# A change to a kernel

A Trainium2 kernel in raw Bass. Each change is traced through the code before it is run; then its result is given, and at the end why.

## The inputs

From the reference program:

~~~python
kernel_name = 'mk_macaron_d2_jaxref_r8_3c898a'
~~~

The reference program's inputs, by name, type and shape:

~~~text
L0_attn_x: float32 [4, 512, 128]
L0_attn_W_in: float32 [128, 512]
L0_attn_dw_kernel: float32 [4, 256]
L0_attn_pw_kernel: float32 [256, 256]
L0_attn_conv_bias: float32 [256]
L0_attn_W_x: float32 [256, 24]
L0_attn_W_dt: float32 [8, 256]
L0_attn_b_dt: float32 [256]
L0_attn_A_log: float32 [256, 8]
L0_attn_D: float32 [256]
L0_attn_W_out: float32 [256, 128]
L0_ffn_W_router: float32 [8, 128]
L0_ffn_W_gate: float32 [8, 512, 128]
L0_ffn_W_up: float32 [8, 512, 128]
L0_ffn_W_down: float32 [8, 128, 512]
L1_attn_Wq: float32 [128, 128]
L1_attn_bq: float32 [128]
L1_attn_Wk: float32 [128, 128]
L1_attn_bk: float32 [128]
L1_attn_Wv: float32 [128, 128]
L1_attn_bv: float32 [128]
L1_attn_Wo: float32 [128, 128]
L1_attn_bo: float32 [128]
L1_ffn_W_exp: float32 [128, 512]
L1_ffn_b_exp: float32 [512]
L1_ffn_up_weights: float32 [9, 256, 2, 2]
L1_ffn_up_bias: float32 [512]
L1_ffn_down_weights: float32 [9, 256, 2, 2]
L1_ffn_W_con: float32 [512, 128]
L1_ffn_b_con: float32 [128]
L1_ffn_down_bias: float32 [128]
~~~

## The kernel

This version passes the check below. Parts that the changes do not touch are left out, as marked.

~~~python
from contextlib import ExitStack
import concourse.bass as bass
from concourse import mybir
STAGES = 6
P = 128
ALU = mybir.AluOpType
ACT = mybir.ActivationFunctionType
AX = mybir.AxisListType
F32 = mybir.dt.float32
BF16 = mybir.dt.bfloat16
I32 = mybir.dt.int32
def macaron_kernel(nc, t, out):
    TOK, D = t["x"].shape
    NT = TOK // P
    NB = 4
    TPB = NT // NB
    L = TPB * P
    E = t["w_router"].shape[1]
    F = t["w_gate"].shape[2]
    FC = F // P
# ... lines 21 to 27 left out
    STG = t["up_w"].shape[0]
    NH = 16
    HD = D // NH
    GH = 4
    NG = NH // GH
    SEG = [0, 512, 1024, 896]
    PTW = 1280
    EPS = 1e-5
    CT = NT + 1
    NST = 2 * NT + E - 1
# ... lines 38 to 44 stand in the diff
            return ctx.enter_context(nc.sbuf_tensor(name, shape, dt))
        def sem(name):
            return ctx.enter_context(nc.semaphore(name))
        ps = ctx.enter_context(nc.psum_tensor("ps", [P, 8, 512], F32))
        def bank(k):
            return ps[:, k, :]
        x = sb("x", [P, NT, D])
        xn = sb("xn", [P, NB, TPB, D])
        xnT = sb("xnT", [P, TOK])
# ... lines 54 to 58 left out
        ident = sb("ident", [P, P])
# ... lines 60 to 68 stand in the diff
        first4 = sb("first4", [P, E, TPB])
        steps = sb("steps", [P, E, CT - 1])
        tnum = sb("tnum", [1, NST + 3, E])
        before = sb("before", [P, P])
# ... lines 73 to 97 left out
        ve2 = sb("ve2", [P, NB + 1])
# ... lines 99 to 103 left out
            def take(self, count, pattern=None, **k):
                a = ar[:, self.at:self.at + count]
                self.at += count
                assert self.at <= ARENA, self.at
                return a.rearrange(pattern, **k) if pattern else a
# ... lines 109 to 112 left out
        xg = m.take(2 * D, "p (b f) -> p b f", b=2)
# ... lines 114 to 164 left out
        wq = a.take(4 * D, "p (w d) -> p w d", w=4)
        wv = a.take(D)
        wo = a.take(D)
        cs = a.take(2 * L, "p (w l) -> p w l", w=2)
        t1 = a.take(L)
# ... lines 170 to 187 stand in the diff
        qk_dram = nc.dram_tensor("qk_parts", [NB, 3, 2, P, L], BF16, kind="Internal").ap()
        xs_dram = nc.dram_tensor("slot_rows", [(SPARE + 1) * P, D], F32, kind="Internal").ap()
        ys_dram = nc.dram_tensor("slot_results", [NST * P, D], F32, kind="Internal").ap()
        m_dram = nc.dram_tensor("row_maxima", [NB, NH, L], BF16, kind="Internal").ap()
        x_loaded = sem("x_loaded")
        const_loaded = sem("const_loaded")
        moe_loaded = sem("moe_loaded")
# ... lines 195 to 202 left out
        xn_turned = sem("xn_turned")
        xnT_ready = sem("xnT_ready")
# ... lines 205 to 261 left out
        ff_o_used = sem("ff_o_used")
# ... lines 263 to 268 stand in the diff
        parts_stored = sem("parts_stored")
        qk_loaded = sem("qk_loaded")
        v_ready = sem("v_ready")
        max_psum = sem("max_psum")
        max_used = sem("max_used")
        m_turned = sem("m_turned")
        m_copied = sem("m_copied")
        m_stored = sem("m_stored")
        m_loaded = sem("m_loaded")
        s_psum = sem("s_psum")
        p_ready = sem("p_ready")
        pv_psum = sem("pv_psum")
        o_copied = sem("o_copied")
        o_turned = sem("o_turned")
        on_ready = sem("on_ready")
        on_turned = sem("on_turned")
        onT_ready = sem("onT_ready")
        ao_psum = sem("ao_psum")
        ao_used = sem("ao_used")
        x_done = sem("x_done")
# ... lines 289 to 297 stand in the diff
            sp.dma_start(x[:, :, :], x_tiles).then_inc(x_loaded, 16)
            for dst, src in ((ident[:, :], t["ident"]), (wr[:, :], t["w_router"]), (r8[:, :], t["rank8"]),
# ... lines 300 to 308 stand in the diff
                     (bqk[:, :], t["bqk"]), (abr[:, 0, :], t["bv"]), (abr[:, 1, :], t["bo"]),
                     (va_[:, 0, :], t["w_exp"]), (va_[0:1, 1, :], t["b_exp"])]
            for dst, src in small:
                sp.dma_start(dst, src).then_inc(small_loaded, 16)
            def moe(u):
                def load(j, q):
                    r = sp.value_load(tabs[0:1, 1, bass.ds(j, 1)], min_val=0, max_val=SPARE)
                    sp.dma_start(xg[:, q, :], xs_dram[bass.ds(r * P, P), :]).then_inc(xg_loaded[q], 16)
                def store(j, q):
                    sp.dma_start(ys_dram[bass.ds(j * P, P), :], yt[:, q, :]).then_inc(y_stored[q], 16)
                t0, n0 = u * (NST + 1), u * NST
# ... lines 320 to 338 left out
            if STAGES > 1:
                sp.wait_ge(combined, NB)
                sp.wait_ge(fly_turned, 1)
                for dst, src in ((pwt, t["pw"]), (wxT, t["wxT"]), (wz, t["wz"]), (wout, t["w_out"]),
                                 (wx3, t["w_x3"]), (self_[0:96], t["sel"])):
                    sp.dma_start(dst, src).then_inc(scan_loaded, 16)
            if STAGES > 2:
                moe(1)
            if STAGES > 4:
                sp.wait_ge(ff_o_used, NB)
# ... lines 349 to 372 stand in the diff
                             x[:, TPB * b:TPB * (b + 1), :]).then_inc(out_stored, 16)
            sp.wait_ge(out_stored, 16 * NB)
        @block.gpsimd
        def _(pool):
            chain = [0]
            def link(ins):
                chain[0] += 1
                ins.then_inc(pool_chain, 1)
                pool.wait_ge(pool_chain, chain[0])
            def ln_rstd(n):
                pool.wait_ge(ln_stats_ready, n + 1)
                link(nc.gpsimd.tensor_scalar(ve[:, :], mv[:, n % 2, :, 1], EPS, None, ALU.add))
                nc.gpsimd.tensor_tensor(rs[:, n % 2, :], ve[:, :], mhalf[:, :], ALU.pow).then_inc(ln_rstd_ready, 1)
# ... lines 386 to 398 left out
            def gather(u):
                pool.wait_ge(y_stored[0], 16 * (ST0 * (u + 1) + 1))
                pool.wait_ge(y_stored[1], 16 * (ST1 * (u + 1) + 1))
                for g in range(NB):
                    if NB * u + g >= 2:
                        pool.wait_ge(combined, NB * u + g - 1)
                    for k in range(2):
                        for i in range(TPB):
                            nc.gpsimd.indirect_dma_start(
                                yg[:, g % 2, k, i, :], None, ys_dram[:, :],
# ... lines 409 to 414 stand in the diff
                w = bw[:, k % 2, :].rearrange("p (n s o i) -> p n s o i", n=nb, s=strd, o=2)
                for q in range(parts):
                    np_ = P if q == 0 else 1
                    a_ = src[0:np_, q, :].rearrange("p (n o s) -> p n o s", n=nb, o=2)
# ... lines 419 to 426 left out
            def load_stage(k):
                src = t["up_w"][k] if k < STG else t["down_w"][2 * STG - 1 - k]
                pool.dma_start(bw[:, k % 2, :], src.partition_broadcast(P)).then_inc(bw_loaded[k % 2], 16)
            def fly(k0, parts, up):
                load_stage(k0)
                load_stage(k0 + 1)
                src, dst = va_, vb_
                for k in range(k0, k0 + STG):
# ... lines 435 to 437 left out
                    src, dst = dst, src
# ... lines 439 to 443 left out
            for g in range(NB):
                ln_rstd(g)
                scatter(0, g)
            pad(0)
            pool.wait_ge(small_loaded, 16 * 14)
# ... lines 449 to 456 stand in the diff
                    scatter(1, g)
                pad(1)
                pool.dma_start(va_[:, 0, :], t["w_conT"]).then_inc(wcon_loaded, 16)
                pool.wait_ge(wcon_loaded, 16)
# ... lines 461 to 473 stand in the diff
                return nc.tensor.matmul(o, l, r, start=first, stop=last)
            def turn(n):
                pe.wait_ge(xn_ready, n + 1)
                if n >= 1:
                    pe.wait_ge(xnT_ready, n)
                for k in range(TPB):
                    ins = nc.tensor.transpose(ps[:, 7, k * P:(k + 1) * P], xn[:, n % NB, k, :], ident[:, :])
                ins.then_inc(xn_turned, 1)
# ... lines 482 to 550 left out
            def scan(n0):
                pe.wait_ge(scan_loaded, 16 * 6)
                pe.wait_ge(scan_vec_ready, 1)
                for k in range(TAPS):
                    for c in range(C2):
                        ins = mm(ps[:, k // 2, (k % 2) * DI:(k % 2 + 1) * DI], wxs[:, k, c, :], pwt[:, c, :],
                                 first=(c == 0), last=(c == C2 - 1))
                ins.then_inc(cw_psum, 1)
# ... lines 559 to 565 stand in the diff
                        pe.wait_ge(scan_used, b)
# ... lines 567 to 572 left out
                    for c in range(C2):
                        mm(bank(2 + c), wz[:, c * P:(c + 1) * P], xb_).then_inc(z_psum, 1)
# ... lines 575 to 609 left out
                    for k in range(TPB):
                        for c in range(C2):
                            ins = mm(ps[:, 6, k * P:(k + 1) * P], yz[:, c, k * P:(k + 1) * P], wout[:, c, :],
# ... lines 613 to 620 stand in the diff
                    for c in range(HC):
                        if n * HC + c >= 2:
                            pe.wait_ge(ff_g_ready, n * HC + c - 1)
                        mm(bank(c % 2), wup[:, c * P:(c + 1) * P], xnT[:, b * L:(b + 1) * L]).then_inc(ff_h_psum, 1)
                    if n >= 2:
                        pe.wait_ge(ff_o_used, n - 1)
                    pe.wait_ge(ff_g_ready, n * HC + HC)
                    for k in range(TPB):
                        o_ = ps[:, 2 + b % 2, k * P:(k + 1) * P]
                        mm(o_, ones[0:1, :], ffbr[0:1, 2, :], True, False)
# ... lines 631 to 717 stand in the diff
            for g in range(NB):
                pre(0, g, 0)
# ... lines 720 to 725 stand in the diff
                    pre(1, g, 2 * NB)
# ... lines 727 to 732 stand in the diff
            if STAGES > 5:
                ffn(1, 5 * NB)
        @block.scalar
        def _(act):
            chain = [0]
            def link(ins):
                chain[0] += 1
                ins.then_inc(act_chain, 1)
                act.wait_ge(act_chain, chain[0])
            def take_turned(n, g):
                act.wait_ge(xn_turned, n + 1)
                nc.scalar.copy(xnT[:, g * L:(g + 1) * L], bank(7)).then_inc(xnT_ready, 1)
            def moe(u, n0):
# ... lines 746 to 754 left out
                def tile(j, q):
                    act.wait_ge(gate_ready, j + (n1 + 1))
                    nc.scalar.activation(sil[:, q, :], bank(q), ACT.Silu).then_inc(sil_ready, 1)
                    copy_x(j + 1, 1 - q)
                    act.wait_ge(h_turned, j + (n1 + 1))
                    nc.scalar.copy(hT[:, q, :], bank(4)).then_inc(hT_ready, 1)
# ... lines 761 to 765 left out
            def scan(n0):
                act.wait_ge(cw_psum, 1)
# ... lines 768 to 774 stand in the diff
                        act.wait_ge(xc_psum, 2 * b + c + 1)
                        nc.scalar.activation(xc[:, c, :], bank(c), ACT.Silu,
                                             bias=cbias[:, c:c + 1]).then_inc(xc_ready, 1)
                    for c in range(C2):
                        act.wait_ge(z_psum, 2 * b + c + 1)
                        nc.scalar.activation(sz[:, c, :], bank(2 + c), ACT.Silu).then_inc(sz_ready, 1)
                    act.wait_ge(xd_psum, b + 1)
                    nc.scalar.copy(xdf[0:R, :], ps[0:R, 6, :]).then_inc(xd_act, 1)
                    nc.scalar.copy(hib[0:96, :], ps[0:96, 6, :]).then_inc(xd_act, 1)
                    nc.scalar.copy(xsb[0:32, :], ps[0:32, 6, :]).then_inc(xd_act, 1)
                    act.wait_ge(xd_vec, 2 * b + 1)
                    nc.scalar.copy(mib[0:96, :], r1[0:96, :]).then_inc(xd_act, 1)
# ... lines 787 to 797 left out
                    for j in range(NS // 2):
                        for c in range(C2):
                            act.wait_ge(delta_ready, 2 * b + c + 1)
                            for n in (2 * j, 2 * j + 1):
                                ins = nc.scalar.activation(dA[:, c, n, 1:L], dl[:, c, 1:L], ACT.Exp,
# ... lines 803 to 810 stand in the diff
                        act.wait_ge(ff_h_psum, n * HC + c + 1)
                        if n >= 2:
# ... lines 813 to 850 stand in the diff
            if STAGES > 5:
                ffn(1, 5 * NB)
        @block.vector
        def _(dve):
            chain = [0]
            v = nc.vector
            def link(ins):
                chain[0] += 1
                ins.then_inc(vec_chain, 1)
                dve.wait_ge(vec_chain, chain[0])
            def norm(n, g):
                q = n % 2
                for k in range(TPB):
                    ins = v.bn_stats(st[:, q, k, :], x[:, TPB * g + k, :])
                link(ins)
                for k in range(TPB):
# ... lines 867 to 874 stand in the diff
                ins.then_inc(xn_ready, 1)
            def wide(a, n=E):
                return a.unsqueeze(2).to_broadcast([P, TPB, n])
            def pick(k, scores):
# ... lines 879 to 942 left out
            def moe(u, n0):
# ... lines 944 to 964 left out
                for g in range(NB):
                    dve.wait_ge(yg_loaded[g % 2], 16 * 2 * TPB * (2 * u + g // 2 + 1))
                    for k in range(2):
                        for i in range(TPB):
                            xi = x[:, TPB * g + i, :]
                            ins = v.scalar_tensor_tensor(xi, yg[:, g % 2, k, i, :],
                                                         gates[:, k, TPB * g + i:TPB * g + i + 1], xi,
                                                         ALU.mult, ALU.add)
                        if k == 0:
# ... lines 974 to 979 stand in the diff
                v.tensor_tensor(ffbr[:, 2, :], ffbr[:, 0, :], ffbr[:, 1, :], ALU.add)
                v.tensor_tensor(bup[:, :], ps[:, 7, 0:HC], ubias[:, :], ALU.add).then_inc(ffn_w_ready, 1)
            def fly_down():
                dve.wait_ge(fly_turned, 2)
                v.tensor_copy(wdn[:, :, :].rearrange("p c d -> p (c d)"), bank(7)).then_inc(ffn_w_ready, 1)
            def scan(n0):
# ... lines 986 to 988 left out
                for k in range(TAPS):
                    for c in range(C2):
                        ins = v.tensor_scalar(wxs[:, k, c, :], wxT[:, c, :], dwc[:, c, k:k + 1], None, ALU.mult)
                ins.then_inc(scan_vec_ready, 1)
                for c in range(C2):
                    v.tensor_scalar(diagD[:, c, :], ident[:, :], dcol[:, c:c + 1], None, ALU.mult)
# ... lines 995 to 1001 stand in the diff
                    dve.wait_ge(xd_act, 4 * b + 4)
                    v.tensor_tensor(r2[0:96, :], r1[0:96, :], mib[0:96, :], ALU.subtract).then_inc(xd_vec, 1)
                    for c in range(C2):
                        dve.wait_ge(sp_ready, 2 * b + c + 1)
                        v.scalar_tensor_tensor(dl[:, c, :], xb, 0.0, lb, ALU.max, ALU.add).then_inc(delta_ready, 1)
# ... lines 1007 to 1009 left out
                    for j in range(NS // 2):
# ... lines 1011 to 1022 left out
                        for c in range(C2):
                            v.tensor_tensor(hs[:, c, js, :], hs[:, c, js, :], ps[:, 4:6, :],
                                            ALU.mult).then_inc(hc_ready, 1)
                    dve.wait_ge(ysum_ready, b + 1)
                    dve.wait_ge(sz_ready, 2 * b + 2)
                    for c in range(C2):
                        v.tensor_tensor(yz[:, c, :], sz[:, c, :], bank(c), ALU.mult).then_inc(yz_ready, 1)
                    dve.wait_ge(o_psum, b + 1)
                    xg = x[:, TPB * b:TPB * (b + 1), :].rearrange("p k d -> p (k d)")
# ... lines 1032 to 1094 stand in the diff
            v.tensor_copy(before_b[:, :], before[:, :])
            v.tensor_copy(ident_b[:, :], ident[:, :]).then_inc(ident_ready, 1)
            v.memset(ve2[:, NB:NB + 1], 0.0).then_inc(y_ready, 1)
# ... lines 1098 to 1118 left out
def kernel(**inputs):
# ... lines 1120 to 1126 left out
    L, E, D = 512, 8, 128
# ... lines 1128 to 1185 left out
    for name, a in arrays.items():
        a = np.ascontiguousarray(a, dtype=f32)
        maps["in_" + name] = a
        aps[name] = nc.dram_tensor("in_" + name, a.shape, F32, kind="ExternalInput").ap()
# ... lines 1190 to 1192 left out
    aps["ones_row"] = nc.dram_tensor("in_ones_row", a.shape, BF16, kind="ExternalInput").ap()
# ... lines 1194 to 1197 left out
~~~

## The check

Each version is built for the chip and then run in the instruction-level simulator with its race detector on. The run must end, and the outputs must be finite and agree with the reference within bounds. A version can fail by a data race, a semaphore race, a deadlock, NaN or inf, wrong values, a read of memory that it has not written, or a refusal by the build. The simulator fills memory that was never written with NaN and refuses most reads of bytes that still belong to an earlier tile.

## Change 1, to the kernel above

~~~diff
--- before.py
+++ after.py
@@ -38,7 +38,8 @@
     LD0, LD1 = NST // 2 + 2, NST // 2 + 1
     ST0, ST1 = NST // 2 + 1, NST // 2
     SPARE = E * CT
-    KR = 72
+    KP = 6 * HD
+    KR = KP + 1
     assert D == P and L == 512 and TAPS == 4 and NS == 8 and R == 8
     with ExitStack() as ctx:
         def sb(name, shape, dt=F32):
@@ -60,9 +61,10 @@
         ident_b = sb("ident_b", [P, P], BF16)
         ones = sb("ones", [P, P])
         wr = sb("wr", [P, E])
-        wg = sb("wg", [P, E, F])
-        wu = sb("wu", [P, E, F])
-        wd = sb("wd", [P, E, FC, D])
+        wbig = sb("wbig", [P, 3 * E * F])
+        wg = wbig[:, 0:E * F].rearrange("p (e f) -> p e f", e=E)
+        wu = wbig[:, E * F:2 * E * F].rearrange("p (e f) -> p e f", e=E)
+        wd = wbig[:, 2 * E * F:3 * E * F].rearrange("p (e c d) -> p e c d", e=E, c=FC)
         r8 = sb("r8", [P, E])
         base8 = sb("base8", [P, E])
         lane = sb("lane", [P, E])
@@ -170,18 +172,19 @@
         t2 = a.take(L)
         qk = a.take(2 * L, "p (w l) -> p w l", w=2)
         q1 = a.take(2 * L, "p (w l) -> p w l", w=2)
-        spl = a.take(3 * L, "p f -> p f").bitcast(BF16).rearrange("p (j w l) -> p j w l", j=3, w=2)
-        qs = a.take(NH * L // 2).bitcast(BF16).rearrange("p (h l) -> p h l", h=NH)
-        ks = a.take(NH * L // 2).bitcast(BF16).rearrange("p (h l) -> p h l", h=NH)
-        va = a.take(TPB * NH * 32, "p (k h e) -> p k h e", k=TPB, h=NH)
-        pt = a.take(GH * PTW, "p (h f) -> p h f", h=GH)
+        qs = a.take(NH * L).bitcast(BF16).rearrange("p (b h l) -> p b h l", b=2, h=NH)
+        ks = a.take(NH * L).bitcast(BF16).rearrange("p (b h l) -> p b h l", b=2, h=NH)
+        va = a.take(2 * TPB * NH * 32, "p (b k h e) -> p b k h e", b=2, k=TPB, h=NH)
         ob = a.take(L)
         on = a.take(TPB * D, "p (k e) -> p k e", k=TPB)
-        onT = a.take(L)
         nm = a.take(TPB * NH // 2).bitcast(BF16).rearrange("p (k h) -> p k h", k=TPB)
         mTs = a.take(L // 2).bitcast(BF16)
         rden = a.take(TPB * GH, "p (k j) -> p k j", k=TPB)
         maskf = a.take(2 * P, "p (w d) -> p w d", w=2)
+        pt = wbig[:, 0:2 * GH * PTW].rearrange("p (b h f) -> p b h f", b=2, h=GH)
+        rest = 2 * GH * PTW
+        spl = wbig[:, rest:rest + 3 * L].bitcast(BF16).rearrange("p (j w l) -> p j w l", j=3, w=2)
+        onT = wbig[:, rest + 3 * L:rest + 4 * L]
         maskb = sb("maskb", [P, 2, P], BF16)
         bqk = sb("bqk", [P, 4])
         abr = sb("abr", [1, 2, D])
@@ -263,6 +266,7 @@
         att_loaded = sem("att_loaded")
         att_const = sem("att_const")
         qkv_psum = sem("qkv_psum")
+        qkv_used = sem("qkv_used")
         rope_ready = sem("rope_ready")
         part_act = sem("part_act")
         part_vec = sem("part_vec")
@@ -289,9 +293,12 @@
         out_stored = sem("out_stored")
         x_tiles = t["x"].rearrange("(i p) d -> p i d", p=P)
         out_tiles = out.rearrange("(i p) d -> p i d", p=P)
-        NMAX = [(3, 2, 1), (2, 2, 1), (1, 4, 2), (0, 8, 4)]
-        MAXSTEPS = [(qt, h0, nh, pb) for qt, nh, pb in NMAX for h0 in range(0, NH, nh)]
+        MAXSTEPS = [(qt, h0, nh) for qt, nh in ((3, 1), (2, 1), (1, 2), (0, 4)) for h0 in range(0, NH, nh)]
         NMS = len(MAXSTEPS)
+        PER = -(-NMS // 9)
+        def max_steps(g, k):
+            place = {1: k, 2: NG + k, 3: 2 * NG + k}.get(g, -1)
+            return range(PER * place, min(PER * (place + 1), NMS)) if 0 <= place <= 8 else range(0)
         block = ctx.enter_context(nc.Block())
         @block.sync
         def _(sp):
@@ -300,9 +307,9 @@
                              (base8[:, :], t["base8"]), (lane[:, :], t["lane"]), (first4[:, :, :], t["first4"]),
                              (steps[:, :, :], t["steps"]), (tnum[:, :, :], t["tnum"]), (before[:, :], t["before"])):
                 sp.dma_start(dst, src).then_inc(const_loaded, 16)
-            sp.dma_start(wg[:, :, :], t["w_gate"]).then_inc(moe_loaded, 16)
-            sp.dma_start(wu[:, :, :], t["w_up"]).then_inc(moe_loaded, 16)
-            sp.dma_start(wd[:, :, :, :], t["w_down"]).then_inc(moe_loaded, 16)
+            sp.dma_start(wg, t["w_gate"]).then_inc(moe_loaded, 16)
+            sp.dma_start(wu, t["w_up"]).then_inc(moe_loaded, 16)
+            sp.dma_start(wd, t["w_down"]).then_inc(moe_loaded, 16)
             small = [(ubias[:, :], t["up_bias"]), (ffbr[:, 0, :], t["b_con"]), (ffbr[:, 1, :], t["down_bias"]),
                      (cbias[:, :], t["conv_bias"]), (bdt[:, :], t["b_dt"]), (dcol[:, :], t["dskip"]),
                      (dwc[:, :, :], t["dw"]), (wdt[:, :], t["w_dt"]), (a_neg[:, :, :], t["a_log"]),
@@ -349,24 +356,25 @@
                 for dst, src in ((wq, t["wq"]), (wv, t["wv"]), (wo, t["wo"]), (cs, t["cossin"]),
                                  (maskf, t["mask"])):
                     sp.dma_start(dst, src).then_inc(att_loaded, 16)
-                sp.wait_ge(att_const, 2)
-                sp.dma_start(ks[48:49, :, :], t["ones_row"]).then_inc(att_loaded, 16)
+                for q in range(2):
+                    sp.dma_start(ks[KP:KR, q, :, :], t["ones_row"]).then_inc(att_loaded, 16)
                 for b in range(NB):
+                    q = b % 2
                     sp.wait_ge(part_vec, 2 * b + 2)
                     sp.wait_ge(part_act, 2 * b + 2)
                     sp.dma_start(qk_dram[b].rearrange("j w p l -> p j w l"), spl).then_inc(parts_stored, 16)
                     sp.wait_ge(parts_stored, 16 * (b + 1))
-                    if b >= 1:
-                        sp.wait_ge(pv_psum, NG * b)
+                    if b >= 2:
+                        sp.wait_ge(s_psum, NH * (b - 1))
                     for r, (i, j) in enumerate(((0, 0), (0, 1), (1, 0), (1, 1), (0, 2), (2, 0))):
-                        sp.dma_start(qs[8 * r:8 * r + 8, :, :],
+                        sp.dma_start(qs[HD * r:HD * (r + 1), q, :, :],
                                      qk_dram[b, i, 0].rearrange("(h d) l -> d h l", d=HD)).then_inc(qk_loaded, 16)
-                        sp.dma_start(ks[8 * r:8 * r + 8, :, :],
+                        sp.dma_start(ks[HD * r:HD * (r + 1), q, :, :],
                                      qk_dram[b, j, 1].rearrange("(h d) l -> d h l", d=HD)).then_inc(qk_loaded, 16)
                     sp.wait_ge(m_copied, b + 1)
                     sp.dma_start(m_dram[b], mTs[0:NH, :]).then_inc(m_stored, 16)
                     sp.wait_ge(m_stored, 16 * (b + 1))
-                    sp.dma_start(qs[48:49, :, :], m_dram[b].unsqueeze(0)).then_inc(m_loaded, 16)
+                    sp.dma_start(qs[KP:KR, q, :, :], m_dram[b].unsqueeze(0)).then_inc(m_loaded, 16)
             for b in range(NB):
                 sp.wait_ge(x_done, b + 1)
                 sp.dma_start(out_tiles[:, TPB * b:TPB * (b + 1), :],
@@ -409,6 +417,10 @@
                                 bass.IndirectOffsetOnAxis(ap=dense[:, NT * k + TPB * g + i:NT * k + TPB * g + i + 1],
                                                           axis=0),
                             ).then_inc(yg_loaded[g % 2], 16)
+                    if STAGES > 2 * u + 1 and g >= 1:
+                        ln_rstd(NB * (2 * u + 1) + g - 1)
+                if STAGES > 2 * u + 1:
+                    ln_rstd(NB * (2 * u + 1) + NB - 1)
             def stage(k, strd, parts, src, dst, up):
                 nb = HID // (2 * strd)
                 pool.wait_ge(bw_loaded[k % 2], 16 * (k // 2 + 1))
@@ -449,8 +461,6 @@
             fly(0, 2, True)
             nc.gpsimd.tensor_copy(wup[:, :], vb_[:, 0, :]).then_inc(fly_ready, 1)
             gather(0)
-            for n in range(NB, NB * min(STAGES, 2)):
-                ln_rstd(n)
             if STAGES > 2:
                 for g in range(NB):
                     ln_rstd(2 * NB + g)
@@ -461,13 +471,11 @@
                 fly(STG, 1, False)
                 pool.sem_inc(fly_ready, 1)
                 gather(1)
-            for n in range(3 * NB, NB * STAGES):
-                if n == 4 * NB:
+            for n in range(4 * NB, NB * STAGES):
+                ln_rstd(n)
+                if n == 5 * NB - 1:
                     pool.wait_ge(ff_o_used, NB)
-                    nc.gpsimd.memset(qs[0:KR, :, :], 0.0)
-                    nc.gpsimd.memset(va[:, :, :, :], 1.0)
-                    nc.gpsimd.memset(ks[0:KR, :, :], 0.0).then_inc(att_const, 1)
-                ln_rstd(n)
+                    nc.gpsimd.memset(va, 1.0).then_inc(att_const, 1)
         @block.tensor
         def _(pe):
             def mm(o, l, r, first=True, last=True):
@@ -559,7 +567,6 @@
                 pe.wait_ge(cw_ready, 1)
                 pe.wait_ge(scan_vec_ready, 2)
                 for b in range(NB):
-                    turn(n0 + b)
                     pe.wait_ge(xnT_ready, n0 + b + 1)
                     xb_ = xnT[:, b * L:(b + 1) * L]
                     if b >= 1:
@@ -613,8 +620,6 @@
                                      first=(c == 0), last=(c == 1))
                     ins.then_inc(o_psum, 1)
             def ffn(u, n0):
-                for g in range(NB):
-                    turn(n0 + g)
                 for b in range(NB):
                     n = u * NB + b
                     pe.wait_ge(xnT_ready, n0 + b + 1)
@@ -631,87 +636,130 @@
                         for c in range(HC):
                             ins = mm(o_, gT[:, b % 2, c, k * P:(k + 1) * P], wdn[:, c, :], False, c == HC - 1)
                     ins.then_inc(ff_o_psum, 1)
+                    if u == 0 and STAGES > 4 and b >= 1:
+                        turn(n0 + NB + b - 1)
+                if u == 0 and STAGES > 4:
+                    turn(n0 + 2 * NB - 1)
             def attend(n0):
-                pe.wait_ge(att_loaded, 16 * 5)
-                for b in range(NB):
-                    turn(n0 + b)
+                def project(b):
                     pe.wait_ge(xnT_ready, n0 + b + 1)
+                    xb_ = xnT[:, b * L:(b + 1) * L]
                     if b >= 1:
-                        pe.wait_ge(ao_used, b)
-                    for w in range(4):
-                        mm(bank(w), wq[:, w, :], xnT[:, b * L:(b + 1) * L]).then_inc(qkv_psum, 1)
+                        pe.wait_ge(max_used, NMS * b)
+                    mm(bank(5), wq[:, 0, :], xb_).then_inc(qkv_psum, 1)
+                    mm(bank(6), wq[:, 1, :], xb_).then_inc(qkv_psum, 1)
+                    if b >= 1:
+                        pe.wait_ge(m_copied, b)
+                    mm(bank(7), wq[:, 2, :], xb_).then_inc(qkv_psum, 1)
+                    pe.wait_ge(qkv_used, 5 * b + 1)
+                    mm(bank(5), wq[:, 3, :], xb_).then_inc(qkv_psum, 1)
+                    pe.wait_ge(qkv_used, 5 * b + 2)
                     for k in range(TPB):
-                        o_ = ps[:, 4, k * P:(k + 1) * P]
+                        o_ = ps[:, 6, k * P:(k + 1) * P]
                         mm(o_, ones[0:1, :], abr[0:1, 0, :], True, False)
-                        ins = mm(o_, xnT[:, b * L + k * P:b * L + (k + 1) * P], wv, False, True)
+                        ins = mm(o_, xb_[:, k * P:(k + 1) * P], wv, False, True)
                     ins.then_inc(qkv_psum, 1)
-                    pe.wait_ge(v_ready, b + 1)
-                    pe.wait_ge(rope_ready, b + 1)
-                    pe.wait_ge(qk_loaded, 16 * 12 * (b + 1))
-                    pe.wait_ge(att_loaded, 16 * 6)
-                    for j, (qt, h0, nh, pb) in enumerate(MAXSTEPS):
+                def maxima(b, steps_):
+                    q = b % 2
+                    for j in steps_:
+                        qt, h0, nh = MAXSTEPS[j]
                         n = b * NMS + j
-                        if n >= 3:
-                            pe.wait_ge(max_used, n - 2)
+                        if j == 0:
+                            pe.wait_ge(qk_loaded, 16 * 12 * (b + 1))
+                            pe.wait_ge(qkv_used, 5 * b + 5)
+                        if n >= 2:
+                            pe.wait_ge(max_used, n - 1)
                         w_ = P * (qt + 1)
                         for h in range(h0, h0 + nh):
-                            k_ = 2 * (j % 3) + (h - h0) // pb
-                            c_ = ((h - h0) % pb) * w_
-                            mm(ps[:, k_, c_:c_ + w_], qs[0:48, h, qt * P:(qt + 1) * P], ks[0:48, h, 0:w_],
-                               True, False)
-                            ins = mm(ps[:, k_, c_ + qt * P:c_ + w_], ident_b[:, :], maskb[:, 0, :], False, True)
+                            c_ = (h - h0) * w_
+                            mm(ps[:, 5 + j % 2, c_:c_ + w_], qs[0:KP, q, h, qt * P:(qt + 1) * P],
+                               ks[0:KP, q, h, 0:w_], True, False)
+                            ins = mm(ps[:, 5 + j % 2, c_ + qt * P:c_ + w_], ident_b[:, :], maskb[:, 0, :],
+                                     False, True)
                         ins.then_inc(max_psum, 1)
-                    pe.wait_ge(max_used, (b + 1) * NMS)
+                def turn_max(b):
+                    pe.wait_ge(max_used, NMS * (b + 1))
+                    if b >= 2:
+                        pe.wait_ge(xnT_ready, n0 + NB + b - 1)
                     mt_ = ps[0:NH, 7, 0:L // 2].bitcast(BF16)
                     for k in range(TPB):
                         ins = nc.tensor.transpose(mt_[:, k * P:(k + 1) * P], nm[:, k, :], ident_b[:, :])
                     ins.then_inc(m_turned, 1)
-                    pe.wait_ge(m_loaded, 16 * (b + 1))
-                    def scores(h):
-                        n = b * NH + h
-                        if h >= 2:
-                            pe.wait_ge(p_ready, n - 1)
-                        s_ = ps[:, 3 * (h % 2):3 * (h % 2) + 3, :].rearrange("p k f -> p (k f)")
-                        for kt in range(TPB):
-                            w_ = L - kt * P
-                            mm(s_[:, SEG[kt]:SEG[kt] + w_], ks[0:KR, h, kt * P:(kt + 1) * P],
-                               qs[0:KR, h, kt * P:L], True, False)
-                            ins = mm(s_[:, SEG[kt]:SEG[kt] + P], ident_b[:, :], maskb[:, 1, :], False, True)
-                        ins.then_inc(s_psum, 1)
-                    def values(g):
-                        pe.wait_ge(p_ready, b * NH + GH * (g + 1))
-                        if b * NG + g >= 1:
-                            pe.wait_ge(o_copied, b * NG + g)
-                        for kt in range(TPB):
-                            w_ = L - kt * P
-                            for j in range(GH):
-                                ins = nc.tensor.matmul(ps[32 * j:32 * j + 32, 6, kt * P:L], va[:, kt, GH * g + j, :],
-                                                       pt[:, j, SEG[kt]:SEG[kt] + w_],
-                                                       start=(kt == 0), stop=(kt == TPB - 1))
+                def scores(n, k):
+                    b, q, h = n // NG, n // NG % 2, GH * (n % NG) + k
+                    if n % NG == 0 and k == 0:
+                        pe.wait_ge(m_loaded, 16 * (b + 1))
+                    if GH * n + k:
+                        pe.wait_ge(p_ready, GH * n + k)
+                    s_ = ps[:, 0:3, :].rearrange("p k f -> p (k f)")
+                    for kt in range(TPB):
+                        w_ = L - kt * P
+                        mm(s_[:, SEG[kt]:SEG[kt] + w_], ks[0:KR, q, h, kt * P:(kt + 1) * P],
+                           qs[0:KR, q, h, kt * P:L], True, False)
+                        ins = mm(s_[:, SEG[kt]:SEG[kt] + P], ident_b[:, :], maskb[:, 1, :], False, True)
+                    ins.then_inc(s_psum, 1)
+                def values(n, kt):
+                    b, q, g = n // NG, n // NG % 2, n % NG
+                    if kt == 0:
+                        pe.wait_ge(p_ready, GH * (n + 1))
+                        pe.wait_ge(v_ready, b + 1)
+                        if n >= 1:
+                            pe.wait_ge(o_copied, n)
+                    w_ = L - kt * P
+                    for j in range(GH):
+                        ins = nc.tensor.matmul(ps[32 * j:32 * j + 32, 3, kt * P:L], va[:, q, kt, GH * g + j, :],
+                                               pt[:, n % 2, j, SEG[kt]:SEG[kt] + w_],
+                                               start=(kt == 0), stop=(kt == TPB - 1))
+                    if kt == TPB - 1:
                         ins.then_inc(pv_psum, 1)
-                    def turn_o(g):
-                        n = b * NG + g
-                        pe.wait_ge(o_copied, n + 1)
-                        pe.wait_ge(on_ready, n) if g >= 1 else None
-                        for k in range(TPB):
-                            ins = nc.tensor.transpose(ps[:, 7, k * P:(k + 1) * P], ob[:, k * P:(k + 1) * P],
-                                                      ident[:, :])
-                        ins.then_inc(o_turned, 1)
-                    for g in range(NG):
-                        for h in range(GH * g, GH * g + GH):
-                            scores(h)
-                        values(g)
-                        turn_o(g)
+                def turn_o(n):
+                    pe.wait_ge(o_copied, n + 1)
+                    if n >= 1:
+                        pe.wait_ge(on_ready, n)
+                    if n // NG >= 2 or (n // NG == 1 and n % NG >= 2):
+                        pe.wait_ge(ao_used, (n - 2) // NG)
+                    for k in range(TPB):
+                        ins = nc.tensor.transpose(ps[:, 4, k * P:(k + 1) * P], ob[:, k * P:(k + 1) * P], ident[:, :])
+                    ins.then_inc(o_turned, 1)
+                def turn_on(b):
                     pe.wait_ge(on_ready, NG * (b + 1))
                     for k in range(TPB):
-                        ins = nc.tensor.transpose(ps[:, 7, k * P:(k + 1) * P], on[:, k, :], ident[:, :])
+                        ins = nc.tensor.transpose(ps[:, 4, k * P:(k + 1) * P], on[:, k, :], ident[:, :])
                     ins.then_inc(on_turned, 1)
+                def output(b):
                     pe.wait_ge(onT_ready, b + 1)
                     for k in range(TPB):
-                        o_ = ps[:, 0, k * P:(k + 1) * P]
+                        o_ = ps[:, 4, k * P:(k + 1) * P]
                         mm(o_, ones[0:1, :], abr[0:1, 1, :], True, False)
                         ins = mm(o_, onT[:, k * P:(k + 1) * P], wo, False, True)
                     ins.then_inc(ao_psum, 1)
+                pe.wait_ge(att_loaded, 16 * 7)
+                pe.wait_ge(att_const, 2)
+                project(0)
+                maxima(0, range(NMS))
+                turn_max(0)
+                for n in range(NB * NG + 3):
+                    b, g = divmod(n, NG)
+                    if g == 0 and b + 1 < NB:
+                        project(b + 1)
+                    for k in range(GH):
+                        if n < NB * NG:
+                            scores(n, k)
+                        if k == 0 and 2 <= n < NB * NG + 2:
+                            turn_o(n - 2)
+                        if b + 1 < NB:
+                            maxima(b + 1, max_steps(g, k))
+                        if 1 <= n <= NB * NG:
+                            values(n - 1, k)
+                        if g == 1 and b >= 1:
+                            if k == 1:
+                                turn_on(b - 1)
+                            if k == 3:
+                                output(b - 1)
+                        if g == 2 and b >= 1 and k == 1 and STAGES > 5:
+                            turn(n0 + NB + b - 1)
+                        if g == 3 and b + 1 < NB and k == 1:
+                            turn_max(b + 1)
             pe.wait_ge(const_loaded, 16 * 9)
             pe.wait_ge(ident_ready, 1)
             pe.wait_ge(small_loaded, 16 * 14)
@@ -720,6 +768,8 @@
             moe(0, 0)
             fly_up()
             if STAGES > 1:
+                for g in range(NB):
+                    turn(NB + g)
                 scan(NB)
             if STAGES > 2:
                 for g in range(NB):
@@ -727,6 +777,8 @@
                 moe(1, 2 * NB)
                 fly_down()
             if STAGES > 3:
+                for g in range(NB):
+                    turn(3 * NB + g)
                 ffn(0, 3 * NB)
             if STAGES > 4:
                 attend(4 * NB)
@@ -768,7 +820,6 @@
                 nc.scalar.copy(cw.rearrange("p k o -> p (k o)"),
                                ps[:, 0:2, :].rearrange("p k f -> p (k f)")).then_inc(cw_ready, 1)
                 for b in range(NB):
-                    take_turned(n0 + b, b)
                     if b >= 1:
                         act.wait_ge(scan_used, b)
                     for c in range(C2):
@@ -803,8 +854,6 @@
                                                            scale=a_neg[:, c, n:n + 1])
                             ins.then_inc(dA_ready, 1)
             def ffn(u, n0):
-                for g in range(NB):
-                    take_turned(n0 + g, g)
                 for b in range(NB):
                     n = u * NB + b
                     for c in range(HC):
@@ -813,38 +862,66 @@
                             act.wait_ge(ff_o_psum, n - 1)
                         nc.scalar.activation(gT[:, b % 2, c, :], bank(c % 2), ACT.Gelu,
                                              bias=bup[:, c:c + 1]).then_inc(ff_g_ready, 1)
+                    if u == 0 and STAGES > 4 and b >= 1:
+                        take_turned(n0 + NB + b - 1, b - 1)
+                if u == 0 and STAGES > 4:
+                    take_turned(n0 + 2 * NB - 1, NB - 1)
             def attend(n0):
-                for b in range(NB):
-                    take_turned(n0 + b, b)
+                def high(b):
                     act.wait_ge(rope_ready, b + 1)
+                    if b >= 1:
+                        act.wait_ge(parts_stored, 16 * b)
                     nc.scalar.copy(spl[:, 0, :, :], qk).then_inc(part_act, 1)
+                def middle(b):
                     act.wait_ge(part_vec, 2 * b + 1)
                     nc.scalar.copy(spl[:, 1, :, :], q1).then_inc(part_act, 1)
+                def copy_max(b):
                     act.wait_ge(m_turned, b + 1)
+                    if b >= 1:
+                        act.wait_ge(m_stored, 16 * b)
                     nc.scalar.copy(mTs[0:NH, :], ps[0:NH, 7, 0:L // 2].bitcast(BF16)).then_inc(m_copied, 1)
-                    for g in range(NG):
-                        if b * NG + g >= 1:
-                            act.wait_ge(pv_psum, b * NG + g)
-                        for j in range(GH):
-                            h = GH * g + j
-                            act.wait_ge(s_psum, b * NH + h + 1)
-                            s_ = ps[:, 3 * (h % 2):3 * (h % 2) + 3, :].rearrange("p k f -> p (k f)")
-                            nc.scalar.activation(pt[:, j, :], s_[:, 0:PTW], ACT.Exp,
+                nc.scalar.preload_act_table(ACT.Exp)
+                high(0)
+                middle(0)
+                copy_max(0)
+                s_ = ps[:, 0:3, :].rearrange("p k f -> p (k f)")
+                for n in range(NB * NG + 3):
+                    b, g = divmod(n, NG)
+                    for k in range(GH):
+                        if n < NB * NG:
+                            act.wait_ge(s_psum, GH * n + k + 1)
+                            if n >= 2:
+                                act.wait_ge(pv_psum, n - 1)
+                            nc.scalar.activation(pt[:, n % 2, k, :], s_[:, 0:PTW], ACT.Exp,
                                                  scale=float(HD) ** -0.5).then_inc(p_ready, 1)
-                        act.wait_ge(pv_psum, b * NG + g + 1)
-                        if b * NG + g >= 1:
-                            act.wait_ge(o_turned, b * NG + g)
-                        nc.scalar.copy(ob, bank(6)).then_inc(o_copied, 1)
-                    act.wait_ge(on_turned, b + 1)
-                    nc.scalar.copy(onT, bank(7)).then_inc(onT_ready, 1)
+                        if g == 0 and b + 1 < NB and k == 1:
+                            high(b + 1)
+                        if g == 0 and b + 1 < NB and k == 2:
+                            middle(b + 1)
+                        if g == 1 and b >= 1 and k == 1:
+                            act.wait_ge(on_turned, b)
+                            nc.scalar.copy(onT, bank(4)).then_inc(onT_ready, 1)
+                        if g == 2 and b >= 1 and k == 1 and STAGES > 5:
+                            take_turned(n0 + NB + b - 1, b - 1)
+                        if g == 3 and b + 1 < NB and k == 1:
+                            copy_max(b + 1)
+                    if 1 <= n <= NB * NG:
+                        act.wait_ge(pv_psum, n)
+                        if n >= 2:
+                            act.wait_ge(o_turned, n - 1)
+                        nc.scalar.copy(ob, bank(3)).then_inc(o_copied, 1)
             moe(0, 0)
             act.wait_ge(small_loaded, 16 * 14)
             nc.scalar.activation(a_neg[:, :, :], a_neg[:, :, :], ACT.Exp).then_inc(aexp_ready, 1)
             if STAGES > 1:
+                for g in range(NB):
+                    take_turned(NB + g, g)
                 scan(NB)
             if STAGES > 2:
                 moe(1, 2 * NB)
             if STAGES > 3:
+                for g in range(NB):
+                    take_turned(3 * NB + g, g)
                 ffn(0, 3 * NB)
             if STAGES > 4:
                 attend(4 * NB)
@@ -867,8 +944,8 @@
                     ins = v.bn_aggr(mv[:, q, k, :], st[:, q, k, :])
                 ins.then_inc(ln_stats_ready, 1)
                 dve.wait_ge(ln_rstd_ready, n + 1)
-                if n >= 2:
-                    dve.wait_ge(xn_turned, n - 1)
+                if n >= NB:
+                    dve.wait_ge(xn_turned, n - NB + 1)
                 for k in range(TPB):
                     ins = v.tensor_scalar(xn[:, g, k, :], x[:, TPB * g + k, :], mv[:, q, k, 0:1], rs[:, q, k:k + 1],
                                           ALU.subtract, ALU.mult)
@@ -974,6 +1051,8 @@
                             link(ins)
                     ins.then_inc(combined, 1)
                     dve.wait_ge(combined, NB * u + g + 1)
+                    if STAGES > 2 * u + 1:
+                        norm(n0 + NB + g, g)
             def fly_up():
                 dve.wait_ge(small_loaded, 16 * 14)
                 dve.wait_ge(fly_turned, 1)
@@ -995,7 +1074,6 @@
                     link(v.memset(dA[:, c, :, 0:1], 0.0))
                 v.tensor_copy(selb[0:96, :, :], self_[0:96]).then_inc(scan_vec_ready, 1)
                 for b in range(NB):
-                    norm(n0 + b, b)
                     dve.wait_ge(xd_act, 4 * b + 3)
                     v.tensor_tensor(r1[0:96, :], ps[0:96, 6, :], hib[0:96, :], ALU.subtract).then_inc(xd_vec, 1)
                     dve.wait_ge(xd_vec, 2 * b + 1)
@@ -1032,63 +1110,83 @@
                     v.tensor_tensor(xg, xg, bank(6), ALU.add).then_inc(scan_used, 1)
                     dve.wait_ge(scan_used, b + 1)
             def ffn(u, n0):
-                for g in range(NB):
-                    norm(n0 + g, g)
                 for b in range(NB):
                     n = u * NB + b
                     dve.wait_ge(ff_o_psum, n + 1)
                     xg = x[:, TPB * b:TPB * (b + 1), :].rearrange("p k d -> p (k d)")
                     v.scalar_tensor_tensor(xg, bank(2 + b % 2), 0.5, xg, ALU.mult, ALU.add).then_inc(ff_o_used, 1)
-                dve.wait_ge(ff_o_used, NB * (u + 1))
+                    dve.wait_ge(ff_o_used, n + 1)
+                    if u == 0 and STAGES > 4:
+                        norm(n0 + NB + b, b)
             def attend(n0):
                 dve.wait_ge(att_loaded, 16 * 5)
                 v.tensor_copy(maskb[:, :, :], maskf).then_inc(att_const, 1)
-                for b in range(NB):
-                    norm(n0 + b, b)
+                def rope(b):
+                    if b >= 1:
+                        dve.wait_ge(part_act, 2 * b)
                     for w in range(2):
+                        dve.wait_ge(qkv_psum, 5 * b + 2 * w + 1)
+                        v.scalar_tensor_tensor(t1, bank(5 + 2 * w), bqk[:, 2 * w:2 * w + 1], cs[:, 0, :],
+                                               ALU.add, ALU.mult).then_inc(qkv_used, 1)
                         dve.wait_ge(qkv_psum, 5 * b + 2 * w + 2)
-                        v.scalar_tensor_tensor(t1, bank(2 * w), bqk[:, 2 * w:2 * w + 1], cs[:, 0, :],
-                                               ALU.add, ALU.mult)
-                        link(v.scalar_tensor_tensor(t2, bank(2 * w + 1), bqk[:, 2 * w + 1:2 * w + 2], cs[:, 1, :],
-                                                    ALU.add, ALU.mult))
+                        v.scalar_tensor_tensor(t2, bank(6 - w), bqk[:, 2 * w + 1:2 * w + 2], cs[:, 1, :],
+                                               ALU.add, ALU.mult).then_inc(qkv_used, 1)
+                        dve.wait_ge(qkv_used, 5 * b + 2 * w + 2)
+                        ins = v.tensor_tensor(qk[:, w, :], t1, t2, ALU.add)
                         if w == 0:
-                            if b >= 1:
-                                dve.wait_ge(parts_stored, 16 * b)
-                            link(v.tensor_tensor(qk[:, 0, :], t1, t2, ALU.add))
-                        else:
-                            v.tensor_tensor(qk[:, 1, :], t1, t2, ALU.add).then_inc(rope_ready, 1)
+                            link(ins)
+                    ins.then_inc(rope_ready, 1)
+                    dve.wait_ge(qkv_psum, 5 * b + 5)
+                    if b >= 2:
+                        dve.wait_ge(pv_psum, NG * (b - 1))
+                    if b == 0:
+                        dve.wait_ge(att_const, 2)
+                    v.tensor_copy(va[:, b % 2, :, :, 0:HD],
+                                  bank(6).rearrange("p (k h e) -> p k h e", k=TPB, h=NH)).then_inc(v_ready, 1)
+                    dve.wait_ge(v_ready, b + 1)
+                    v.memset(ve2[:, 0:1], 0.0).then_inc(qkv_used, 1)
                     dve.wait_ge(part_act, 2 * b + 1)
                     v.tensor_tensor(q1, qk, spl[:, 0, :, :], ALU.subtract).then_inc(part_vec, 1)
                     dve.wait_ge(part_act, 2 * b + 2)
                     v.tensor_tensor(spl[:, 2, :, :], q1, spl[:, 1, :, :], ALU.subtract).then_inc(part_vec, 1)
-                    dve.wait_ge(qkv_psum, 5 * b + 5)
-                    if b == 0:
-                        dve.wait_ge(att_const, 2)
-                    v.tensor_copy(va[:, :, :, 0:HD],
-                                  bank(4).rearrange("p (k h e) -> p k h e", k=TPB, h=NH)).then_inc(v_ready, 1)
-                    for j, (qt, h0, nh, pb) in enumerate(MAXSTEPS):
+                def maxima(b, steps_):
+                    for j in steps_:
+                        qt, h0, nh = MAXSTEPS[j]
+                        if j == 0 and b >= 1:
+                            dve.wait_ge(m_turned, b)
                         dve.wait_ge(max_psum, b * NMS + j + 1)
-                        w_ = P * (qt + 1)
-                        k_ = 2 * (j % 3)
-                        if pb == 1:
-                            src = ps[:, k_:k_ + 2, 0:w_]
-                        else:
-                            src = ps[:, k_:k_ + 2, :].rearrange("p k (h f) -> p (k h) f", f=w_)
+                        src = ps[:, 5 + j % 2, 0:nh * P * (qt + 1)].rearrange("p (h f) -> p h f", h=nh)
                         v.tensor_reduce(nm[:, qt, h0:h0 + nh], src, AX.X, ALU.max, negate=True).then_inc(max_used, 1)
-                    for g in range(NG):
-                        n = b * NG + g
-                        dve.wait_ge(o_turned, n + 1)
-                        o4 = bank(7).rearrange("p (k j e) -> p k j e", k=TPB, j=GH)
-                        link(v.reciprocal(rden, o4[:, :, :, HD]))
-                        for k in range(TPB):
-                            ins = v.tensor_tensor(
-                                on[:, k, 32 * g:32 * g + 32].rearrange("p (j e) -> p j e", j=GH), o4[:, k, :, 0:HD],
-                                rden[:, k, :].unsqueeze(2).to_broadcast([P, GH, HD]), ALU.mult)
-                        ins.then_inc(on_ready, 1)
-                    dve.wait_ge(ao_psum, b + 1)
-                    xg = x[:, TPB * b:TPB * (b + 1), :].rearrange("p k d -> p (k d)")
-                    v.tensor_tensor(xg, xg, bank(0), ALU.add).then_inc(ao_used, 1)
-                    dve.wait_ge(ao_used, b + 1)
+                def divide(n):
+                    g = n % NG
+                    if g == 0 and n:
+                        dve.wait_ge(on_turned, n // NG)
+                    dve.wait_ge(o_turned, n + 1)
+                    o4 = bank(4).rearrange("p (k j e) -> p k j e", k=TPB, j=GH)
+                    link(v.reciprocal(rden, o4[:, :, :, HD]))
+                    for k in range(TPB):
+                        ins = v.tensor_tensor(
+                            on[:, k, 32 * g:32 * g + 32].rearrange("p (j e) -> p j e", j=GH), o4[:, k, :, 0:HD],
+                            rden[:, k, :].unsqueeze(2).to_broadcast([P, GH, HD]), ALU.mult)
+                    ins.then_inc(on_ready, 1)
+                rope(0)
+                maxima(0, range(NMS))
+                for n in range(NB * NG + 3):
+                    b, g = divmod(n, NG)
+                    if g == 0 and b + 1 < NB:
+                        rope(b + 1)
+                    for k in range(GH):
+                        if k == 0 and 2 <= n < NB * NG + 2:
+                            divide(n - 2)
+                        if b + 1 < NB:
+                            maxima(b + 1, max_steps(g, k))
+                        if g == 1 and b >= 1 and k == 3:
+                            dve.wait_ge(ao_psum, b)
+                            xg_ = x[:, TPB * (b - 1):TPB * b, :].rearrange("p k d -> p (k d)")
+                            v.tensor_tensor(xg_, xg_, bank(4), ALU.add).then_inc(ao_used, 1)
+                            dve.wait_ge(ao_used, b)
+                            if STAGES > 5:
+                                norm(n0 + NB + b - 1, b - 1)
             dve.wait_ge(const_loaded, 16 * 9)
             dve.wait_ge(x_loaded, 16)
             v.memset(ones_b[:, :], 1.0)
~~~

### Trace

1. The hunks, in the diff's order.
- KR becomes 49 (KP = 48). The weights become views of `wbig`; `pt`, `spl`, `onT` alias it; `qs`, `ks`, `va` become double.
- A new semaphore `qkv_used`; MAXSTEPS is cut to one bank per step; `max_steps` spreads them.
- SP: `ks` ones rows, the `s_psum` guard on `qs`/`ks`, the slot index q.
- Pool: `ln_rstd` moves into `gather`; the memsets of `qs` and `ks` go; the `va` memset comes after `ln_rstd(19)`.
- PE: `turn` calls leave `scan`, `ffn` and the old attention loop. `ffn(0)` now does the attention's turns. `attend` is pipelined over banks 0-2 (scores), 3 (values), 4 (turns and output), 5-7 (projection, maxima, turns).
- ACT: `take_turned` moves to match; `attend` is restaged, with `preload_act_table`.
- DVE: the `norm` guard becomes `xn_turned >= n - NB + 1`; norms move into `moe`, `ffn`, `attend`.

2. Aliases in `wbig`. `pt` takes 2*4*1280 = 10240 words, `spl` 1536, `onT` 512: 12288 in all. `wbig` holds 24*F words, which is 12288 at F = 512, the width of the Silu input `bank(q)`. The expert weights are last read by PE in `moe(1)`. The first new writer, `high(0)`, waits `rope_ready`, which follows `qkv_psum`, a later PE matmul. The Trainium skill states on its TensorE page that matmuls complete in program order, so this aliasing closes.

3. Arena. Attention sums to 26928 words, 3072 more than before. ARENA is left out, so that total against the limit cannot be formed.

4. Rows of `qs` and `ks`. Six DMAs fill partitions 0-47 of slot q. Row 48 of `ks` comes from `ones_row` and of `qs` from `m_dram`. `scores` reads 0:49 and waits `m_loaded`; PE waited `att_loaded` 112 = 7 DMAs (five, plus two ones rows). No byte of rows 49-71 is read now, so dropping the zero memset closes. Block 2 overwrites slot 0 after `s_psum` 16, which is all heads of block 0.

5. `ln_rstd` order. Pool runs 0-3, then 4-7 in `gather(0)`, 8-11, 12-15 in `gather(1)`, 16-19, the memset, 20-23. DVE norms run in the same order: `moe` gives 4+g and 12+g, `ffn(0)` gives 16+b, `attend` gives 20+b-1. In `gather`, group g's loads are issued before `ln_rstd` of g-1, so DVE can reach that norm. No cycle there.

6. `xn` slots. norm(n) writes slot n%4 and waits turn(n-4). For n = 16 that is `xn_turned` 13. Closed.

7. Turns inside `ffn(0)`. PE at b = 1 runs turn(16) after `ff_o_psum` 2; DVE's norm(16) needs only the first `ff_o_psum`. ACT runs take_turned(16) after its block-1 Gelus, and group 0 of `xnT` was read by then. The last one is turn(19), on PE, which writes all of `ps[:, 7, :]`; ACT then does `act.wait_ge(xn_turned, n + 1)` (20) and copies `bank(7)`, raising `xnT_ready` to 20.

8. Does anything hold PE's next write of bank 7 behind that copy? After turn(19), PE enters `attend` and executes `pe.wait_ge(att_loaded, 16 * 7)`, `pe.wait_ge(att_const, 2)`, then `project(0)`, whose first wait is `pe.wait_ge(xnT_ready, n0 + b + 1)` = 17. It then issues matmuls to banks 5 and 6. The guard `pe.wait_ge(m_copied, b)` is under `if b >= 1`, so `mm(bank(7), wq[:, 2, :], xb_)` follows with no other wait.

9. Could one of those waits carry the order indirectly? `xnT_ready` 17 is take_turned(16), three copies too early.
- `att_loaded` comes from SP, whose printed gate is `sp.wait_ge(ff_o_used, NB)`, a DVE count.
- `att_const` comes from Pool, after `ln_rstd(19)` and `ff_o_used` 4, and from DVE's `maskb` copy, after norm(19).
- norm(19) waits `xn_turned` 16, not 20, and no `xnT_ready`.
None of SP, Pool or DVE waits for ACT's copy of turn(19). So the ACT read of bank 7 and the PE overwrite are unordered. In the old loop `turn(n0 + b)` was followed by the wait for exactly its own `xnT_ready`; hoisting the turns left that wait three short. On its PSUM page the Trainium skill says that two engines on one bank and quadrant at once are a collision, reads included. A long wait for weights may hide it in time, but that is no dependency.

10. The other hoisted turns. turn(4) follows PE's `fly_up()`, and DVE reads `ps[:, 7, 0:HC]` into `bup`. Formerly `scan_vec_ready` (set after DVE's `fly_up`) came before that turn. Now norm(4) sits in DVE's `moe(0)`, so `xn_ready` 5 no longer proves that the bank was read. Likewise turn(12) after `fly_down()`, where DVE copies `bank(7)` into `wdn`. Whether PE's fly functions end by waiting `ffn_w_ready` is in left-out lines, so these two stay open.

11. Later uses of bank 7 in `attend`. project(b+1) waits `m_copied` b+1. turn(20+b-1) waits `xn_ready` from a norm that DVE runs after rope(b+1). turn_max(b) for b >= 2 waits `xnT_ready` n0+NB+b-1. For iteration 3, scores(12, 0) waits `m_loaded`, which follows the fourth `m_copied`. All close.

12. Banks 5 and 6. The wq3 matmul waits `qkv_used` 5b+1 before it reuses bank 5; V waits 5b+2 for bank 6; maxima start at 5b+5, and project(b) waits `max_used` 36*b (16+16+8+4 = 44 steps in fact, so NMS*b = 44*b; PER = 5, nine places cover 45). Closed.

13. Bank 4 and deadlock. turn_o(n) waits `on_ready` n; turn_on waits all four divides; output waits `onT_ready`; the next turn_o, at g = 2, waits `ao_used` (n-2)//NG: n = 6 in turn_o terms waits 1, satisfied by DVE at g = 1, k = 3. The three engines follow matching schedules, so no cycle shows.

14. Weighing. The bank-7 overwrite in `project(0)` against ACT's take_turned(19) has no ordering path in the printed lines and is the firm finding. The possible fly races are the same kind and would come earlier. The unseen arena size is the main rival. The forecast is a data race on PSUM bank 7.

Verdict before the run: it fails with a data race (chance of passing: 12 in 100).

### Result

The version failed with a semaphore race.

~~~text
SemaphoreRace: DVE (I-6427) waits for semaphore $175 att_loaded >= 80, which can be met by SP (I-352) (incremented it to 16), SP (I-353) (incremented it to 32), SP (I-354) (incremented it to 48), SP (I-355) (incremented it to 64), SP (I-356) (incremented it to 80) and also by SP (I-354) (incremented it to 48), SP (I-355) (incremented it to 64), SP (I-356) (incremented it to 80), SP (I-357) (incremented it to 96), SP (I-358) (incremented it to 112): on hardware the wait may pass after either.
~~~

## Trying a fix

The message says that DVE's wait for `att_loaded` >= 80 can be met by the first five loads (16 to 80), or by a set that uses the sixth and seventh (96 and 112) in place of earlier ones. SP issues five loads, 5 * 16 = 80, and then two `ones_row` loads. Formerly SP first waited `att_const` 2, whose DVE increment follows this very wait. The change deleted that line, so the late increments are ordered neither after the wait nor after the five. DVE must count all seven, 112, as PE already does; restoring SP's wait would tie the rows to Pool's memset again. The PE wait found in steps 8 and 9 is a separate slip of a count too small: `project` needs `xnT_ready` n0 + NB before it writes bank 7, so it is mended too.

~~~diff
--- before.py
+++ after.py
@@ -643,5 +643,5 @@
             def attend(n0):
                 def project(b):
-                    pe.wait_ge(xnT_ready, n0 + b + 1)
+                    pe.wait_ge(xnT_ready, n0 + NB)
                     xb_ = xnT[:, b * L:(b + 1) * L]
                     if b >= 1:
@@ -1120,5 +1120,5 @@
                         norm(n0 + NB + b, b)
             def attend(n0):
-                dve.wait_ge(att_loaded, 16 * 5)
+                dve.wait_ge(att_loaded, 16 * 7)
                 v.tensor_copy(maskb[:, :, :], maskf).then_inc(att_const, 1)
                 def rope(b):
~~~

All seven SP loads are issued without any wait on DVE, so 112 is reached, and no eighth increment exists to stand in for one. `xnT_ready` 20 is raised by ACT's last copy in `ffn(0)`, before ACT waits for anything in `attend`, so neither wait makes a cycle. The main risk is a second fault that this one hid: DVE's read of bank 7 in `fly_up` against turn(4), whose guard may lie in left-out lines, or a race in the new pipeline. Chance of passing: 66 in 100.

The patched version failed with a data race.

~~~text
PsumBankConflict: PSUM bank conflict (core 0): DVE READ(ps) and the earlier PE WRITE(ps) both use PSUM bank 4, partitions 0-31, and nothing orders them: the earlier instruction is PE instruction #1976 and engine DVE is only synchronized with PE instructions through #1964. Two engines may not access one 2048-byte PSUM bank within the same 32-partition quadrant at the same time, reads included and whether or not their bytes overlap (here partitions 0-127 on PE and 0-127 on DVE): the bank is one single-ported RAM per partition and the hardware does not arbitrate. On trn2 the NEFF runs to completion and NRT reports TRAINIUM_NC_ERROR_TYPE_PSUM_COLLISION (NRT_EXEC_COMPLETED_WITH_ERR, code 1004), a colliding read can return corrupted data and a colliding Activation or DVE write is mostly dropped; measured for every pairing of a PE write, an Activation read or write and a DVE read or write in one block, clean across quadrants and across banks. Order the two with a semaphore wait, or put them on different banks. (neuron-cc's scheduler fences such pairs, in a pass concourse does not run; Tile 
~~~

### A second try, on top of the first

The first fault is gone, and another that it hid now shows; the message's end is cut. DVE's read of bank 4 is likely its `ao_used` addition: it waits `ao_psum` b, so it knows PE only through the last matmul of `output(b - 1)`, #1964. After that matmul PE issues the 8 matmuls of `scores(n, 0)` and the 4 transposes of `turn_o(n - 2)`: 1964 + 12 = 1976, the unordered write. `output(0)` runs at n = 5, so the first overwriter is `turn_o(4)` at n = 6. Its guard starts only at `n % NG >= 2`, hence at 6, and counts (n - 2) // NG, so `turn_o(8)` and `turn_o(12)` are also one short. Step 13 took the pipeline's index for the argument. In the argument, every n from NG up needs `ao_used` n // NG.

~~~diff
--- before.py
+++ after.py
@@ -717,6 +717,6 @@
                     if n >= 1:
                         pe.wait_ge(on_ready, n)
-                    if n // NG >= 2 or (n // NG == 1 and n % NG >= 2):
-                        pe.wait_ge(ao_used, (n - 2) // NG)
+                    if n >= NG:
+                        pe.wait_ge(ao_used, n // NG)
                     for k in range(TPB):
                         ins = nc.tensor.transpose(ps[:, 4, k * P:(k + 1) * P], ob[:, k * P:(k + 1) * P], ident[:, :])
~~~

`turn_o(4)`, `turn_o(8)` and `turn_o(12)` now wait for `ao_used` 1, 2 and 3. DVE raises each at g = 1, k = 3, before the `divide` that needs that turn, and its own waits there are met by PE work issued earlier, so no cycle appears. The other bank hand-overs in `attend` recount cleanly. A later race or wrong values hidden so far remain possible, in the tail or the second `ffn`. Chance of passing: 84 in 100.

The patched version passed the check.

The run confirms that the three waits together pass; it does not prove the `xnT_ready` hunk, which no run tested alone, and the patched version was not run on a chip. This is a cure. In `project(0)`, banks 5 and 6 lose their overlap with ACT's last copy, since `turn(19)` had already waited for `xnT_ready` 19; a wait before bank 7 alone would keep it. "issued without any wait on DVE": SP first waits for `ff_o_used` NB, a DVE count, but DVE raises it in `ffn(0)`, before its `att_loaded` wait, so there is still no cycle. "DVE must count all seven": a separate semaphore would also do. "every n from NG up needs": within a block, later turns get the order through `on_ready`.

## Why change 1 failed

The rule is the one on the Trainium skill's DMA page: with DMAs in flight sharing a semaphore, an intermediate count does not tell which bytes have landed. Before the change, `sp.wait_ge(att_const, 2)` put the `ones_row` DMA after DVE's own wait, because DVE raises `att_const` only after it, through the `maskb` copy. So five loads were all that could make 80.

A chip is exposed too. The very next instruction copies `maskf` into `maskb`, and the short row loads could fill the count while `maskf` is incomplete; that outcome was not run. `cs` is protected, since `rope` first waits for `qkv_psum`, which follows PE's wait for 112.

The second fault falls under the PSUM rule of step 9: two engines on one bank and quadrant need a semaphore between them. The old loop added the output from bank 0, while the turns used bank 7. The change put both on bank 4, with a guard that misses the first turn after each addition.

The trace in hindsight. Step 1 omitted the deleted `sp.wait_ge(att_const, 2)`. Step 4 then checked only PE's `att_loaded` 112, and step 9 named `att_loaded` without visiting DVE's `16 * 5`. It was assumed that every waiter's threshold matched the new DMA count; seven DMAs against 80 was in the printed diff.

The bank-7 hazard of steps 8 and 9 fits the code, but no run reported it. The patched version lacks it, since `project` now waits for `xnT_ready` n0 + NB.

Step 13 is false about the next `turn_o`: at g = 2 of loop trip 6 the call is `turn_o(4)`, which had no `ao_used` wait. The second run reported a conflict on bank 4 that fits it.

Step 12 wrote 36*b before correcting to 44.

To carry over. When a change removes a wait between DMAs that share a semaphore, recheck every waiter on it: a threshold below the total now in flight no longer identifies which transfers have landed.
